# Faster start-up: separate load semaphores, the first batch's stack copies shared between the SP and Pool queues, and paced copies for the second batch

A Trainium2 kernel in raw Bass, reviewed for correctness before it was run.

## The reference

~~~python
import numpy as np
import jax
import jax.numpy as jnp
def _softmax(x, axis=-1):
    return jax.nn.softmax(x, axis=axis)
def _gelu(x):
    return jax.nn.gelu(x, approximate=True)
def _silu(x):
    return jax.nn.silu(x)
def _sigmoid(x):
    return jax.nn.sigmoid(x)
def _layernorm(x, axis=-1, eps=1e-05):
    m = jnp.mean(x, axis=axis, keepdims=True)
    v = jnp.var(x, axis=axis, keepdims=True)
    return (x - m) / jnp.sqrt(v + eps)
def _scatter_add(tgt, idx, src, axis=0):
    return tgt.at[idx].add(src)
def _segment_sum(src, seg, n):
    return jax.ops.segment_sum(src, seg, n)
kernel_name = 'mk_seq_postln_d1_jaxref_r8_bdf2ec'
def setup_inputs(seed: int=0):
    np.random.seed(seed)
    _w = jnp.asarray
    def _L0_attn_setup():
        import jax, jax.numpy as jnp
        import numpy as np
        NUM_HEADS = 16
        FOCUS_FACTOR = 1.6
        HEAD_REGION = {0: 0, 1: 1, 2: 2}
        def _region_multipliers(seq_len: int, num_heads: int, factor: float) -> jnp.ndarray:
            first_end = max(1, seq_len // 3)
            second_end = max(first_end + 1, 2 * seq_len // 3)
            pos = jnp.arange(seq_len)
            regions = [pos < first_end, (pos >= first_end) & (pos < second_end), pos >= second_end]
            mult = np.ones((num_heads, seq_len), dtype=np.float32)
            mult = jnp.asarray(mult)
            for h, r in HEAD_REGION.items():
                if h < num_heads:
                    mult = mult.at[h].set(1.0 + (factor - 1.0) * regions[r].astype(jnp.float32))
            return mult
        key = jax.random.key(seed)
        k1, k2, k3, k4, k5 = jax.random.split(key, 5)
        B, S, D = (2, 256, 128)
        return {'hidden_states': jax.random.normal(k1, (B, S, D), dtype=jnp.float32), 'c_attn_w': jax.random.normal(k2, (D, 3 * D), dtype=jnp.float32) * 0.02, 'c_attn_b': jax.random.normal(k3, (3 * D,), dtype=jnp.float32) * 0.02, 'c_proj_w': jax.random.normal(k4, (D, D), dtype=jnp.float32) * 0.02, 'c_proj_b': jax.random.normal(k5, (D,), dtype=jnp.float32) * 0.02}
    _L0_attn_in = _L0_attn_setup()
    def _L0_ffn_setup():
        import jax, jax.numpy as jnp
        import numpy as np
        import math
        D_IN = 128
        FEATURES = (512, 512, 128)
        BATCH, SEQ = (8, 256)
        def _conn_dense(kernel_bool, x):
            w = jnp.where(kernel_bool, jnp.float32(1.0), jnp.float32(-1.0))
            return x @ w
        key = jax.random.key(seed)
        kx, kk0, kk1, kk2 = jax.random.split(key, 4)
        x = jax.random.normal(kx, (BATCH, SEQ, D_IN), dtype=jnp.float32)
        k0 = jax.random.randint(kk0, (2 * D_IN, FEATURES[0]), 0, 2).astype(jnp.bool_)
        k1 = jax.random.randint(kk1, (FEATURES[0], FEATURES[1]), 0, 2).astype(jnp.bool_)
        k2 = jax.random.randint(kk2, (FEATURES[1], FEATURES[2]), 0, 2).astype(jnp.bool_)
        s0 = jnp.asarray(1.0 / math.sqrt(2 * D_IN), dtype=jnp.float32)
        s1 = jnp.asarray(1.0 / math.sqrt(FEATURES[0]), dtype=jnp.float32)
        s2 = jnp.asarray(1.0 / math.sqrt(FEATURES[1]), dtype=jnp.float32)
        return {'x': x, 'k0': k0, 'k1': k1, 'k2': k2, 's0': s0, 's1': s1, 's2': s2}
    _L0_ffn_in = _L0_ffn_setup()
    _d = {'L0_attn_hidden_states': _L0_attn_in['hidden_states'], 'L0_attn_c_attn_w': _L0_attn_in['c_attn_w'], 'L0_attn_c_attn_b': _L0_attn_in['c_attn_b'], 'L0_attn_c_proj_w': _L0_attn_in['c_proj_w'], 'L0_attn_c_proj_b': _L0_attn_in['c_proj_b'], 'L0_ffn_k0': _L0_ffn_in['k0'], 'L0_ffn_k1': _L0_ffn_in['k1'], 'L0_ffn_k2': _L0_ffn_in['k2'], 'L0_ffn_s0': _L0_ffn_in['s0'], 'L0_ffn_s1': _L0_ffn_in['s1'], 'L0_ffn_s2': _L0_ffn_in['s2']}
    _x0 = _d['L0_attn_hidden_states']
    _d['L0_attn_hidden_states'] = jax.random.normal(jax.random.fold_in(jax.random.key(seed), 1), (16, 512, 128), dtype=_x0.dtype)
    del _x0
    return _d
def reference(L0_attn_hidden_states, L0_attn_c_attn_w, L0_attn_c_attn_b, L0_attn_c_proj_w, L0_attn_c_proj_b, L0_ffn_k0, L0_ffn_k1, L0_ffn_k2, L0_ffn_s0, L0_ffn_s1, L0_ffn_s2):
    def _L0_attn_ref(hidden_states, c_attn_w, c_attn_b, c_proj_w, c_proj_b):
        import jax, jax.numpy as jnp
        import numpy as np
        NUM_HEADS = 16
        FOCUS_FACTOR = 1.6
        HEAD_REGION = {0: 0, 1: 1, 2: 2}
        def _region_multipliers(seq_len: int, num_heads: int, factor: float) -> jnp.ndarray:
            first_end = max(1, seq_len // 3)
            second_end = max(first_end + 1, 2 * seq_len // 3)
            pos = jnp.arange(seq_len)
            regions = [pos < first_end, (pos >= first_end) & (pos < second_end), pos >= second_end]
            mult = np.ones((num_heads, seq_len), dtype=np.float32)
            mult = jnp.asarray(mult)
            for h, r in HEAD_REGION.items():
                if h < num_heads:
                    mult = mult.at[h].set(1.0 + (factor - 1.0) * regions[r].astype(jnp.float32))
            return mult
        B, S, D = hidden_states.shape
        H = NUM_HEADS
        hd = D // H
        qkv = hidden_states @ c_attn_w + c_attn_b
        q, k, v = jnp.split(qkv, 3, axis=-1)
        def _reshape(x):
            return x.reshape(B, S, H, hd).transpose(0, 2, 1, 3)
        q, k, v = (_reshape(q), _reshape(k), _reshape(v))
        scores = jnp.einsum('bhqd,bhkd->bhqk', q, k) / jnp.sqrt(jnp.float32(hd))
        causal = jnp.tril(jnp.ones((S, S), dtype=bool))
        mask_value = jnp.finfo(scores.dtype).min
        scores = jnp.where(causal[None, None], scores, mask_value)
        attn = jax.nn.softmax(scores, axis=-1)
        mult = _region_multipliers(S, H, FOCUS_FACTOR)
        scaled = attn * mult[None, :, None, :]
        scaled = scaled / jnp.sum(scaled, axis=-1, keepdims=True)
        div_heads = jnp.zeros((H,), dtype=bool)
        for h in HEAD_REGION:
            if h < H:
                div_heads = div_heads.at[h].set(True)
        attn = jnp.where(div_heads[None, :, None, None], scaled, attn)
        out = jnp.einsum('bhqk,bhkd->bhqd', attn, v)
        out = out.transpose(0, 2, 1, 3).reshape(B, S, D)
        out = out @ c_proj_w + c_proj_b
        return out
    def _L0_ffn_ref(x, k0, k1, k2, s0, s1, s2):
        import jax, jax.numpy as jnp
        import numpy as np
        import math
        D_IN = 128
        FEATURES = (512, 512, 128)
        BATCH, SEQ = (8, 256)
        def _conn_dense(kernel_bool, x):
            w = jnp.where(kernel_bool, jnp.float32(1.0), jnp.float32(-1.0))
            return x @ w
        h = jnp.concatenate([x, -x], axis=-1)
        h = s0 * _conn_dense(k0, h)
        h = jax.nn.relu(h) * 2
        h = s1 * _conn_dense(k1, h)
        h = jax.nn.relu(h) * 2
        h = s2 * _conn_dense(k2, h)
        return h
    x = L0_attn_hidden_states
    x = _layernorm(x + _L0_attn_ref(x, L0_attn_c_attn_w, L0_attn_c_attn_b, L0_attn_c_proj_w, L0_attn_c_proj_b), axis=-1)
    x = _layernorm(x + _L0_ffn_ref(x, L0_ffn_k0, L0_ffn_k1, L0_ffn_k2, L0_ffn_s0, L0_ffn_s1, L0_ffn_s2), axis=-1)
    return x
_drawn_inputs = setup_inputs
def setup_inputs(seed=0):
    import zlib
    import numpy as np
    out = dict(_drawn_inputs(seed))
    spreads = {}
    factors = {'L0_attn_c_attn_w': 8.0,
     'L0_attn_c_attn_b': 8.0,
     'L0_attn_c_proj_w': 7.335,
     'L0_attn_c_proj_b': 2.841}
    for name, (base, spread) in spreads.items():
        noise = np.random.default_rng([zlib.crc32(name.encode()), seed]).standard_normal(out[name].shape)
        drawn = base * np.exp(spread * noise) if base else spread * noise
        out[name] = jnp.asarray(drawn.astype(out[name].dtype))
    for name, factor in factors.items():
        out[name] = (out[name] * factor).astype(out[name].dtype)
    return out
~~~

## The kernel before

This version passed the check below.

Parts that the change does not touch are left out, as marked.

~~~python
from contextlib import ExitStack
import concourse.bass as bass
from concourse import mybir
F32 = mybir.dt.float32
F32R = mybir.dt.float32r
BF16 = mybir.dt.bfloat16
ALU = mybir.AluOpType
ACT = mybir.ActivationFunctionType
AX = mybir.AxisListType
HEADS = 16
FOCUS = 1.6
EPS = 1e-5
NEG = -3.0e38
PLACES = (
    ("xT", 2, (0, 0), (0, 0)),
    ("ffn1_2", -2, (0, 1), (0, 2)),
    ("ffn1_3", -2, (0, 2), (0, 3)),
    ("q", 2, (0, 3), (0, 4)),
    ("k", 2, (0, 4), (0, 5)),
    ("ffn2T", -2, (0, 5), (0, 7)),
    ("v", 1, (0, 7), (0, 8)),
    ("ffn2", -2, (0, 9), (0, 9)),
# ... lines 23 to 36 left out
PLACES_OF_END = (
# ... lines 38 to 53 left out
BATCH_OF = {what: batch for what, batch, _, _ in PLACES}
FFN2_STEPS = ((0, 5), (0, 5), (0, 6), (0, 6))
FFN2_STEPS_OF_END = ((1, 3), (1, 3), (1, 3), (1, 5))
SPLIT_STEPS = {"x1T": (2, 6), "ffn0_0": (2, 9), "ffn0_1": (3, 0), "ffn0_2": (3, 2), "ffn0_3": (3, 3),
              "ffn1_0": (3, 7), "ffn1_1": (3, 9), "ffn1_2": (0, 3), "ffn1_3": (0, 4)}
LAST_SPLIT_OF_END = (1, 3)
MIDDLE_STEP = (1, 0)
NEGMAX_ROWS = ((3, 5), (1, 2))
LN_STATS = ((1, 8), (2, 1))
LN_VAR = ((1, 9), (2, 2))
LN_STATS_OF_END = ((1, 2), (3, 4))
LN_VAR_OF_END = ((1, 2), (3, 5))
MAX_TWICE = ((0, 1), (0, 3), (0, 5))
MAX_NONE = ((2, 1), (2, 2), (2, 7))
SUM_STEPS = (1, 3, 5, 7)
SUMS_OUT = 8
class At:
    def __init__(self, c):
        self.c = c
    def __add__(self, k):
        return At(self.c + k)
    def times(self, per, plus=0):
        return self.c * per + plus
    def of_parity(self, per, plus=0):
        return self.c // 2 * per + plus
    @property
    def parity(self):
        return self.c % 2
def block_kernel(nc, x, w_qkv, b_qkv, w_proj, b_proj, k0, k1, k2, s0, s1, s2, out):
    B, S, D = x.shape
    H, R = HEADS, D // HEADS
    P = 128
    T = S // P
    F = k0.shape[1]
    FT = F // P
    SCALE = float(R) ** -0.5
    G = 4
    STEPS = 10
    HALF = H // 2
    SLOT, ODD = 16, 25
    MAX_RING = 3
    QK_ROWS, MAX_ROW = 72, 72
    ALL_ROWS = MAX_ROW + 3
    FIRST, LAST = -2, B + 1
# ... lines 98 to 114 left out
    with ExitStack() as ctx:
        def sb(name, shape, dt=F32):
            return ctx.enter_context(nc.sbuf_tensor(name, shape, dt))
        def sem(name):
            return ctx.enter_context(nc.semaphore(name))
        score_ps = ctx.enter_context(nc.psum_tensor("score_ps", [P, 2, S], F32))
        max_ps = ctx.enter_context(nc.psum_tensor("max_ps", [P, MAX_RING, S], F32))
        av_ps = ctx.enter_context(nc.psum_tensor("av_ps", [P, S], F32))
        bank_ps = ctx.enter_context(nc.psum_tensor("bank_ps", [P, 2, S], F32))
# ... lines 124 to 167 left out
        h_lo = [sb(f"h{i}_lo", [P, FT, S], F32R) for i in range(2)]
        res2 = sb("res2", [P, T, D])
        raw0 = e[0][:, 0:2, :].rearrange("p a s -> p (a s)").bitcast(mybir.dt.uint8)[:, 0:2 * F]
        raw1 = e[0][:, 2:4, :].rearrange("p a s -> p (a s)").bitcast(mybir.dt.uint8)[:, 0:FT * F]
        raw2 = e[0][:, 4:5, :].rearrange("p a s -> p (a s)").bitcast(mybir.dt.uint8)[:, 0:FT * D]
        w0_half = e[0][:, 5, :]
        wqk_in = e[1][:, 1, 0:2 * D]
        minus_ones = e[1][:, 0, :].bitcast(BF16)[0:3, 0:S]
        w_loaded = sem("w_loaded")
        ffn_loaded = sem("ffn_loaded")
        consts_step = sem("consts_step")
        consts_ready = sem("consts_ready")
        ones_in = [sem(f"ones{i}_in") for i in range(2)]
        setup_step = sem("setup_step")
        x_loaded = sem("x_loaded")
        xres_loaded = sem("xres_loaded")
        xres_biased = sem("xres_biased")
        bank_full = [sem(f"bank{i}_full") for i in range(2)]
        bank_free = [sem(f"bank{i}_free") for i in range(2)]
        split_step = sem("split_step")
        stacked = [[sem(f"stacked{i}_half{half}") for half in range(2)] for i in range(2)]
        v_ready = sem("v_ready")
        max_scored = sem("max_scored")
        max_taken = sem("max_taken")
        rowmax_step = sem("rowmax_step")
        rowmax_in = [sem(f"rowmax_in{i}") for i in range(2)]
        scored = sem("scored")
        exped = sem("exped")
        masked = sem("masked")
        summed = sem("summed")
        av_out = sem("av_out")
        recip_ready = sem("recip_ready")
        ln_step = [sem(f"ln{i + 1}_step") for i in range(2)]
        rstd_ready = [sem(f"rstd{i + 1}_ready") for i in range(2)]
        split_ready = sem("split_ready")
        stored = sem("stored")
        x_tok = x.rearrange("b (t p) d -> b p t d", p=P)
        out_tok = out.rearrange("b (t p) d -> b p t d", p=P)
        block = ctx.enter_context(nc.Block())
        def run(iteration):
            for n in range(FIRST, LAST + 1):
                iteration(At(n))
        def wait_full(eng, u):
            eng.wait_ge(bank_full[u[0]], u[1])
        def wait_free(eng, u):
            eng.wait_ge(bank_free[u[0]], u[1])
        def max_steps(n, g, t):
            each = [2 if (g_, t_) in MAX_TWICE else 0 if (g_, t_) in MAX_NONE else 1
                    for g_ in range(G) for t_ in range(STEPS)]
            first = sum(each[:STEPS * g + t])
            for i in range(first, first + each[STEPS * g + t]):
                quarter = i // STEPS
                b = n + 1 if quarter else n
                if live(b):
                    yield b, (quarter + 3) % G, i % STEPS
# ... lines 223 to 226 left out
        def res1_of(b):
            return x_in if last_batch(b) else res1
        def split_by_dve(b, what):
            return last_batch(b) or (behind_attention(b + 2) and what == "ffn1_3")
        def split_step_of(n, what):
            return LAST_SPLIT_OF_END if behind_attention(n) and what == "ffn1_3" else SPLIT_STEPS[what]
        def full_slot(b, k):
            return (b.c * 9 + k) % 2
        @block.sync
        def _(sp):
            sp.dma_start(x_in[:], x_tok[0]).then_inc(x_loaded, 16)
            sp.dma_start(wqk_in, w_qkv[:, 0:2 * D]).then_inc(w_loaded, 16)
            sp.dma_start(wv[:], w_qkv[:, 2 * D:3 * D]).then_inc(w_loaded, 16)
            for i in range(2):
                for half in range(2):
                    start = D * i + 64 * half
                    with nc.allow_non_contiguous_dma(reason="64 words"):
                        sp.dma_start(bqk[64 * half:64 * half + 64, i:i + 1],
                                     b_qkv[start:start + 64].rearrange("(h r) -> r h", r=R)).then_inc(w_loaded, 16)
            sp.dma_start(bv[:], b_qkv[2 * D:3 * D].partition_broadcast(P)).then_inc(w_loaded, 16)
            sp.dma_start(bp[:], b_proj.partition_broadcast(P)).then_inc(w_loaded, 16)
            sp.dma_start(wp[:], w_proj).then_inc(w_loaded, 16)
            sp.dma_start(raw0.rearrange("p (a n) -> p a n", a=2),
                         k0.rearrange("(a p) n -> p a n", p=P)).then_inc(ffn_loaded, 16)
            sp.dma_start(raw1.rearrange("p (a n) -> p a n", a=FT),
                         k1.rearrange("(a p) n -> p a n", p=P)).then_inc(ffn_loaded, 16)
            sp.dma_start(raw2.rearrange("p (a n) -> p a n", a=FT),
                         k2.rearrange("(a p) n -> p a n", p=P)).then_inc(ffn_loaded, 16)
            for i, s in enumerate((s0, s1, s2)):
                sp.dma_start(scales[:, i:i + 1], s.partition_broadcast(P)).then_inc(ffn_loaded, 16)
            sp.wait_ge(consts_ready, 1)
            for i in range(2):
                sp.dma_start(stack[i][MAX_ROW:ALL_ROWS, :, 1, :],
                             minus_ones.unsqueeze(1).broadcast_to([3, H, S])).then_inc(ones_in[i], 16)
            def stack_half(b, half, levels=(0, 1, 2)):
                for a in range(3):
                    for c in range(3):
                        row = R * (3 * a + c)
                        if max(a, c) in levels:
                            src = parts[b.parity][64 * half:64 * half + 64, c:3 + a + 1:3 + a - c, :]
                            sp.dma_start(stack[b.parity][row:row + R, HALF * half:HALF * half + HALF, :, :],
                                         src).then_inc(stacked[b.parity][half], 16)
            def store(b):
                sp.wait_ge(ln_step[1], b.times(4, 4))
                sp.dma_start(out_tok[b.times(1)], res2[:]).then_inc(stored, 16)
            def later_half(n):
                b = n + 1
                if not live(b) or (b.c == 0):
                    return
                sp.wait_ge(split_step, b.times(3, 3))
                if live(n + -1):
                    sp.wait_ge(scored, (n + -1).times(G * STEPS, 4 * STEPS))
                stack_half(b, 1)
            def earlier_half(n):
                b = n + 2
                if not live(b):
                    return
                if b.c == 0:
                    wait_free(sp, use_of(b, "q"))
                    wait_free(sp, use_of(b, "k"))
                    stack_half(b, 0, levels=(0,))
                    sp.wait_ge(split_step, 2)
                    stack_half(b, 0, levels=(1,))
                    sp.wait_ge(split_step, 3)
                    stack_half(b, 0, levels=(2,))
                    stack_half(b, 1)
                    return
                sp.wait_ge(split_step, b.times(3, 3))
                if live(n):
                    sp.wait_ge(scored, n.times(G * STEPS, 2 * STEPS))
                stack_half(b, 0)
            def iteration(n):
                later_half(n)
                b = n + 3
                if live(b):
                    wait_full(sp, use_of(b + -1, "xT"))
                    sp.dma_start(x_in[:], x_tok[b.times(1)]).then_inc(x_loaded, 16)
                earlier_half(n)
                if live(n + 1):
                    wait_free(sp, use_of(n + 1, "rowmax0"))
# ... lines 307 to 315 left out
        def _(pool):
            step = 0
            for t, v in ((ident, 0.0), (ident_bf, 0.0), (future, 0.0), (mult, FOCUS)):
                nc.gpsimd.memset(t[:], v).then_inc(consts_step, 1)
                step += 1
            nc.gpsimd.memset(minus_half[:], -0.5).then_inc(consts_step, 1)
            nc.gpsimd.memset(minus_ones, -1.0).then_inc(consts_step, 1)
            step += 2
            pool.wait_ge(consts_step, step)
            for t in (ident, ident_bf):
                nc.gpsimd.affine_select(out=t[:], in_=t[:], compare_op=ALU.not_equal, fill=1.0, base=0,
# ... lines 327 to 333 left out
            for h, base, sign in ((0, first_end - 1, -1), (1, -first_end, 1), (2, -second_end, 1),
                                  (1, second_end - 1, -1)):
                pool.wait_ge(consts_step, step)
                nc.gpsimd.affine_select(out=mult[:, :, h:h + 1], in_=mult[:, :, h:h + 1], compare_op=ALU.is_ge,
                                        fill=1.0, base=base, pattern=[[sign * P, T], [0, 1]],
                                        channel_multiplier=sign).then_inc(consts_step, 1)
                step += 1
            pool.wait_ge(consts_step, step)
            nc.gpsimd.memset(recip[:], 1.0).then_inc(consts_ready, 1)
            pool.wait_ge(consts_ready, 1)
            def split(b, k):
                if k == 0:
                    wait_free(pool, use_of(b, "q"))
                    wait_free(pool, use_of(b, "k"))
                else:
                    pool.wait_ge(split_step, b.times(3, k))
                pt = parts[b.parity]
                if k == 0:
                    ins = nc.gpsimd.tensor_tensor(qk[:], qk[:], pt[:, 0:4:3, :], ALU.subtract)
                else:
                    ins = nc.gpsimd.tensor_tensor(pt[:, 2:6:3, :], qk[:], pt[:, 1:5:3, :], ALU.subtract)
                ins.then_inc(split_step, 1)
            def mask(n, g, k):
                buf = e[g % 2]
# ... lines 358 to 361 left out
                else:
                    halves = buf[:, 8:10, :].rearrange("p h (a c) -> p (h a) c", c=2 * P)
                    after, blocks = 10, (halves[:, :, 0:P],)
                pool.wait_ge(exped, n.times(G * STEPS, STEPS * g + after))
                for ap in blocks:
                    last = nc.gpsimd.affine_select(out=ap, in_=ap, compare_op=ALU.is_ge, fill=0.0, base=0,
                                                   pattern=[[0, 4], [1, P]], channel_multiplier=-1)
                last.then_inc(masked, 1)
            def low_part_by_pool(b, layer, m):
                what, k = f"ffn{layer}_{m}", 1 + FT * layer + m
                hi, whole = h_hi[layer][:, m, :], full[:, full_slot(b, k), :]
                wait_free(pool, use_of(b, what))
                nc.gpsimd.tensor_tensor(h_lo[layer][:, m, :], whole, hi.bitcast(F32),
                                        ALU.subtract).then_inc(split_ready, 1)
            def split_rowmax(b, half):
                m, r = rowmax[:, half], rowmax_rest[:, half]
                hi, mid, lo = (rowmax_parts[:, half, :, i, :] for i in range(3))
                pool.wait_ge(max_taken, b.times(G * STEPS, 2 * STEPS * (half + 1)))
                if b.c > 0:
                    wait_full(pool, use_of(b + -1, f"rowmax{half}"))
                nc.gpsimd.tensor_copy(hi, m).then_inc(rowmax_step, 1)
                pool.wait_ge(rowmax_step, b.times(8, 4 * half + 1))
                nc.gpsimd.tensor_tensor(r, m, hi, ALU.subtract).then_inc(rowmax_step, 1)
                pool.wait_ge(rowmax_step, b.times(8, 4 * half + 2))
                nc.gpsimd.tensor_copy(mid, r).then_inc(rowmax_step, 1)
                pool.wait_ge(rowmax_step, b.times(8, 4 * half + 3))
                nc.gpsimd.tensor_tensor(lo, r, mid, ALU.subtract).then_inc(rowmax_step, 1)
            def normalise_tokens(b, i):
                pool.wait_ge(ln_step[i], b.times(4, 3))
                nc.gpsimd.tensor_tensor(rstd[:, i, :], var_eps[:, i, :], minus_half[:],
                                        ALU.pow).then_inc(rstd_ready[i], 1)
                pool.wait_ge(rstd_ready[i], b.times(2, 1))
                nc.gpsimd.tensor_tensor(shift[:, i, :], neg_mean[:, i, :], rstd[:, i, :],
                                        ALU.mult).then_inc(rstd_ready[i], 1)
                if last_batch(b):
                    return
                pool.wait_ge(rstd_ready[i], b.times(2, 2))
                x = res2 if i else res1_of(b)
                for t in range(T):
# ... lines 401 to 403 left out
            def iteration(n):
# ... lines 405 to 408 left out
                def bias_residual():
                    b = n + -1
                    if live(b):
                        pool.wait_ge(xres_loaded, b.times(16, 16))
                        nc.gpsimd.tensor_tensor(x_res[:], x_res[:], bp[:].unsqueeze(1).broadcast_to([P, T, D]),
                                                ALU.add).then_inc(xres_biased, 1)
# ... lines 415 to 447 left out
                masks(2, 2)
                rowmaxes(0)
                low(0, 1)
                low(0, 2)
                low(0, 3)
                masks(3, 0)
                masks(3, 1)
                low(1, 0)
                masks(3, 2)
            pool.wait_ge(w_loaded, 16 * 9)
            run(iteration)
        @block.scalar
        def _(act):
            act.wait_ge(consts_ready, 1)
            nc.scalar.activation(exp_one[:], ident[0:1, 0:1], ACT.Exp)
            act.wait_ge(w_loaded, 16 * 9)
            def take(u, out_ap, func, **kw):
                wait_full(act, u)
                nc.scalar.activation(out_ap, bank_ps[:, u[0], :], func, **kw).then_inc(bank_free[u[0]], 1)
            def exp(n, g, t):
                act.wait_ge(scored, n.times(G * STEPS, STEPS * g + t + 1))
                if n.c == 0 and g == 0 and t == 0:
                    act.wait_ge(setup_step, 9)
                if t == 0 and not (n.c * G + g < 2):
                    act.wait_ge(summed, n.times(G, g - 1))
                nc.scalar.activation(e[g % 2][:, t, :], score_ps[:, t % 2, :], ACT.Exp,
                                     scale=SCALE).then_inc(exped, 1)
            def sums_out(b, pair):
                act.wait_ge(summed, b.times(G, 2 * pair + 2))
                if pair == 0 and b.c > 0:
                    wait_full(act, use_of(b + -1, "tok_1"))
                nc.scalar.activation(avT[:, pair, :], av_ps[:], ACT.Copy).then_inc(av_out, 1)
            def activation_out(b, k, what, func, **kw):
                hi = x1_hi[:] if what == "x1T" else h_hi[int(what[3])][:, int(what[5]), :]
                u = use_of(b, what)
                wait_full(act, u)
                nc.scalar.activation(hi, bank_ps[:, u[0], :], func, **kw)
                if b.c * 9 + k >= 2:
                    act.wait_ge(split_ready, b.times(9, k - 1))
                take(use_of(b, what), full[:, full_slot(b, k), :], func, **kw)
            def rowmax_rows(b, half):
                wait_free(act, use_of(b, f"rowmax{half}"))
                nc.scalar.dma_start(stack[b.parity][MAX_ROW:ALL_ROWS, HALF * half:HALF * half + HALF, 0, :],
                                    rowmaxT[:]).then_inc(rowmax_in[half], 16)
            def iteration(n):
                for g in range(G):
                    for t in range(STEPS):
# ... lines 495 to 505 left out
                        for what, d, _, step in places(n):
# ... lines 507 to 511 left out
                            if what == "xT":
                                if live(b + -2):
                                    wait_full(act, use_of(b + -2, "v"))
                                take(use_of(b, what), xT[b.parity][:], ACT.Copy)
                            if what in ("q", "k"):
                                i = "qk".index(what)
                                if i == 0 and b.c > 0:
                                    act.wait_ge(split_step, b.times(3))
                                if i == 0 and b.c > 1:
                                    for half in range(2):
                                        act.wait_ge(stacked[b.parity][half], b.of_parity(9 * 16))
                                u = use_of(b, what)
                                wait_full(act, u)
                                nc.scalar.activation(parts[b.parity][:, 3 * i, :], bank_ps[:, u[0], :], ACT.Identity,
                                                     bias=bqk[:, i:i + 1])
                                take(u, qk[:, i, :], ACT.Identity, bias=bqk[:, i:i + 1])
                            if what == "ffn2T":
                                take(use_of(b, what), attnT[:], ACT.Identity, scale=scales2[:, 2:3])
                            if what == "attnT":
                                take(use_of(b, what), attnT[:], ACT.Copy)
                            if what == "x1T":
                                activation_out(b, 0, what, ACT.Copy)
                            if what[:4] == "ffn0":
                                activation_out(b, 1 + int(what[5]), what, ACT.Relu, scale=scales[:, 0:1])
                        if (g, t) == MIDDLE_STEP and live(n + 2):
                            act.wait_ge(split_step, (n + 2).times(3, 1))
                            nc.scalar.activation(parts[n.parity][:, 1:5:3, :], qk[:], ACT.Copy).then_inc(split_step, 1)
            run(iteration)
        @block.vector
        def _(dve):
            nc.vector.memset(av_ps[:], 0.0).then_inc(setup_step, 1)
            for i in range(2):
                nc.vector.memset(vaug[i][:], 0.0).then_inc(setup_step, 1)
            dve.wait_ge(w_loaded, 16 * 9)
            for i in range(2):
                for half in range(2):
                    cols = slice(D * i + 64 * half, D * i + 64 * half + 64)
                    last = nc.vector.tensor_copy(
                        wqk[:, i, 64 * half:64 * half + 64].rearrange("p (r h) -> p r h", r=R),
                        wqk_in[:, cols].rearrange("p (h r) -> p r h", r=R))
            last.then_inc(setup_step, 1)
            dve.wait_ge(consts_ready, 1)
            dve.wait_ge(setup_step, 4)
            for i in range(2):
                nc.vector.memset(vaug[i][:, :, :, R:R + 1], 1.0)
                last = nc.vector.memset(vaug[i][:, :, :, ODD + R:ODD + R + 1], 1.0)
            last.then_inc(setup_step, 1)
            dve.wait_ge(setup_step, 5)
            for i in range(2):
                nc.vector.tensor_copy(vaug[i][:, :, 0:2, R:R + 1], mult[:, :, 0:3:2].unsqueeze(3))
                last = nc.vector.tensor_copy(vaug[i][:, :, 0:1, ODD + R:ODD + R + 1], mult[:, :, 1:2].unsqueeze(3))
            last.then_inc(setup_step, 1)
            dve.wait_ge(ffn_loaded, 16 * 6)
            nc.vector.tensor_scalar(scales2[:], scales[:], 2.0, None, ALU.mult).then_inc(setup_step, 1)
            nc.vector.tensor_scalar(w0_half, raw0[:, F:2 * F], -2.0, None, ALU.mult).then_inc(setup_step, 1)
            dve.wait_ge(setup_step, 8)
            nc.vector.scalar_tensor_tensor(w0[:], raw0[:, 0:F], 2.0, w0_half, ALU.mult, ALU.add)
            nc.vector.tensor_scalar(w1[:].rearrange("p a n -> p (a n)"), raw1, 2.0, -1.0, ALU.mult, ALU.add)
            nc.vector.tensor_scalar(w2[:].rearrange("p a n -> p (a n)"), raw2, 2.0, -1.0, ALU.mult,
                                    ALU.add).then_inc(setup_step, 1)
            wait_free(dve, use_of(At(0), "q"))
            wait_free(dve, use_of(At(0), "k"))
            nc.vector.tensor_tensor(qk[:], qk[:], parts[0][:, 0:4:3, :], ALU.subtract).then_inc(split_step, 1)
            dve.wait_ge(split_step, 2)
            nc.vector.tensor_tensor(parts[0][:, 2:6:3, :], qk[:], parts[0][:, 1:5:3, :],
                                    ALU.subtract).then_inc(split_step, 1)
            def take_max(b, g, t):
                buf = max_ps[:, (STEPS * g + t) % MAX_RING, :]
                half, h = g // 2, G * (g % 2)
                if t == 0 and g % 2 == 0 and b.c > 0:
                    dve.wait_ge(rowmax_step, b.times(8, 4 * half - 4))
                dve.wait_ge(max_scored, b.times(G * STEPS, STEPS * g + t + 1))
                def masked_max(qt, i, col):
                    scored_block = buf[:, col:col + P * (qt + 1)]
                    return nc.vector.tensor_tensor_reduce(
                        out=scored_block, in0=scored_block, in1=future[:, P * (T - 1 - qt):S], scale=1.0, scalar=NEG,
                        op0=ALU.add, op1=ALU.max, accum_out=rowmax[:, half, qt, i:i + 1])
# ... lines 589 to 597 left out
            def take_rowmaxT(b, half):
# ... lines 599 to 604 left out
                src = bank_ps[0:3 * HALF, u[0], :].bitcast(BF16)[:, 0:S]
                nc.vector.tensor_copy(rowmaxT[:], src).then_inc(bank_free[u[0]], 1)
            def take_v(b):
                u = use_of(b, "v")
# ... lines 609 to 625 left out
            def normalise(b, k):
                u = use_of(b, f"tok_{k}")
                wait_full(dve, u)
                src = bank_ps[:, u[0], :].rearrange("p (h c) -> p h c", c=SLOT)
                nc.vector.reciprocal(recip[:, k, :].unsqueeze(2), src[:, :, R:R + 1]).then_inc(recip_ready, 1)
                dve.wait_ge(recip_ready, b.times(2, k + 1))
                nc.vector.tensor_tensor(attn[:, 2 * k:2 * k + 2, :].rearrange("p t (h r) -> p (t h) r", r=R),
# ... lines 633 to 635 left out
            def layernorm_stats(b, i, src):
                wait_free(dve, use_of(b, "ffn2" if i else "proj"))
                for t in range(T):
                    ins = nc.vector.bn_stats(stats[:, t, :], src[:, t, :])
# ... lines 640 to 656 left out
            def low_part(b, k, hi, lo):
                nc.vector.tensor_tensor(lo, full[:, full_slot(b, k), :], hi.bitcast(F32),
                                        ALU.subtract).then_inc(split_ready, 1)
            def iteration(n):
                for g in range(G):
# ... lines 662 to 708 left out
                            layernorm_stats(n + -2, 1, res2)
                        if (g, t) == ln_var[0] and live(n + -1):
                            layernorm_var(n + -1, 0)
                        if (g, t) == ln_var[1] and live(n + -2):
                            layernorm_var(n + -2, 1)
            run(iteration)
        @block.tensor
        def _(pe):
            pe.wait_ge(consts_ready, 1)
            pe.wait_ge(w_loaded, 16 * 9)
            pe.wait_ge(setup_step, 6)
            def claim(u):
                if not (isinstance(u[1], int) and u[1] == 1):
                    pe.wait_ge(bank_free[u[0]], u[1] + -1)
                return bank_ps[:, u[0], :]
            def transposes(u, sources, into=None):
                bank = claim(u)
                for i, src in enumerate(sources):
                    last = nc.tensor.transpose(bank[:, P * i:P * i + P], src, ident[:])
                last.then_inc(bank_full[u[0]], 1)
            def max_scores(b, g, t):
                i = STEPS * g + t
                st, out_ap = stack[b.parity], max_ps[:, i % MAX_RING, :]
                if t == 0 and g % 2 == 0:
                    pe.wait_ge(stacked[b.parity][g // 2], b.of_parity(9 * 16, 9 * 16))
                last_use = i - MAX_RING
                if i < MAX_RING:
                    last_use = max(j - G * STEPS for j in range(G * STEPS) if j % MAX_RING == i)
                if not (b.c == 0 and last_use < 0):
                    pe.wait_ge(max_taken, b.times(G * STEPS, last_use + 1))
                def part(h, qt, col):
                    width = P * (qt + 1)
                    return nc.tensor.matmul(out_ap[:, col:col + width], st[0:QK_ROWS, h, 0, P * qt:P * qt + P],
                                            st[0:QK_ROWS, h, 1, 0:width], start=True, stop=True)
# ... lines 743 to 751 left out
            def scores(n, g, t):
                st, out_ap = stack[n.parity], score_ps[:, t % 2, :]
                if t == 0 and g == 0 and n.c == 0:
                    pe.wait_ge(ones_in[0], 16)
                    pe.wait_ge(ones_in[1], 16)
                if t == 0 and g % 2 == 0:
                    pe.wait_ge(rowmax_in[g // 2], n.times(16, 16))
                if not (n.c == 0 and g == 0 and t < 2):
                    pe.wait_ge(exped, n.times(G * STEPS, STEPS * g + t - 1))
                def part(h, kt, col):
                    width = S - P * kt
# ... lines 763 to 773 left out
            def sums(b, g, kt, order):
                if order == 0:
                    pe.wait_ge(masked, b.times(3 * G, 3 * g + 1))
                    if g == 0:
                        pe.wait_ge(v_ready, b.times(1, 1))
                    if g % 2 == 0 and not (b.c == 0 and g == 0):
                        pe.wait_ge(av_out, b.times(2, g // 2))
                elif order == 1:
                    pe.wait_ge(masked, b.times(3 * G, 3 * g + 2))
                elif order == 3:
                    pe.wait_ge(masked, b.times(3 * G, 3 * g + 3))
                odd = g % 2
                for j in range(G):
# ... lines 787 to 799 left out
            def rowmax_transposes(b, half):
                u = use_of(b, f"rowmax{half}")
                pe.wait_ge(rowmax_step, b.times(8, 4 * half + 4))
                bank = claim(u).bitcast(BF16)
                for qt in range(T):
# ... lines 805 to 807 left out
            def token_transposes(b, k):
                if k == 0:
                    pe.wait_ge(av_out, b.times(2, 2))
                transposes(use_of(b, f"tok_{k}"), [avT[:, pair, P * t:P * t + P]
                                                   for t in (2 * k, 2 * k + 1) for pair in range(2)])
            def ffn(b, what, pairs, splits=()):
                u = use_of(b, what)
                bank = claim(u)
                for i, (w, hi, lo) in enumerate(pairs):
                    if splits:
                        pe.wait_ge(split_ready, b.times(9, splits[i]))
                    nc.tensor.matmul(bank, w, hi, start=(i == 0), stop=False)
                    last = nc.tensor.matmul(bank, w, lo, start=False, stop=(i == len(pairs) - 1))
                last.then_inc(bank_full[u[0]], 1)
            def fill(n, g, t):
                b = n + -2
                for k in range(FT):
                    if (g, t) != (FFN2_STEPS_OF_END if behind_attention(n) else FFN2_STEPS)[k] or not live(b):
                        continue
                    u = use_of(b, "ffn2T")
                    pe.wait_ge(split_ready, b.times(9, 6 + k))
                    if k == 0:
                        claim(u)
# ... lines 831 to 838 left out
            def fill_bank(b, what):
                u = use_of(b, what)
                if what[:6] == "rowmax":
                    rowmax_transposes(b, int(what[6]))
                if what[:4] == "ffn1":
                    m = int(what[5])
                    ffn(b, what, [(w1[:, k, P * m:P * m + P], h_hi[0][:, k, :], h_lo[0][:, k, :])
                                  for k in range(FT)], splits=(2, 3, 4, 5) if m == 0 else ())
                if what == "v":
                    bank = claim(u)
                    wait_free(pe, use_of(b, "xT"))
                    for kt in range(T):
                        last = nc.tensor.matmul(bank[:, P * kt:P * kt + P], xT[b.parity][:, P * kt:P * kt + P],
                                                wv[:], start=True, stop=True)
                    last.then_inc(bank_full[u[0]], 1)
                if what == "xT":
                    pe.wait_ge(x_loaded, b.times(16, 16))
                    transposes(u, [x_in[:, i, :] for i in range(T)])
                if what[:3] == "tok":
                    token_transposes(b, int(what[4]))
                if what in ("q", "k"):
                    bank = claim(u)
                    wait_free(pe, use_of(b, "xT"))
                    nc.tensor.matmul(bank, wqk[:, "qk".index(what), :], xT[b.parity][:],
                                     start=True, stop=True).then_inc(bank_full[u[0]], 1)
                if what == "ffn2":
                    wait_free(pe, use_of(b, "ffn2T"))
                    transposes(u, [attnT[:, P * i:P * i + P] for i in range(T)])
                if what == "attnT":
                    wait_free(pe, use_of(b, "tok_1"))
                    transposes(u, [attn[:, i, :] for i in range(T)])
                if what == "proj":
                    bank = claim(u)
                    wait_free(pe, use_of(b, "attnT"))
                    for i in range(T):
                        last = nc.tensor.matmul(bank[:, P * i:P * i + P], attnT[:, P * i:P * i + P], wp[:],
                                                start=True, stop=True)
                    last.then_inc(bank_full[u[0]], 1)
                if what == "x1T":
                    pe.wait_ge(ln_step[0], b.times(4, 4))
                    transposes(u, [res1_of(b)[:, i, :] for i in range(T)])
                if what[:4] == "ffn0":
                    m = int(what[5])
                    if m == 0 and b.c == 0:
                        pe.wait_ge(setup_step, 9)
                    ffn(b, what, [(w0[:, P * m:P * m + P], x1_hi[:], x1_lo[:])], splits=(1,) if m == 0 else ())
            def iteration(n):
# ... lines 886 to 900 left out
_INS = ["L0_attn_hidden_states", "L0_attn_c_attn_w", "L0_attn_c_attn_b", "L0_attn_c_proj_w", "L0_attn_c_proj_b",
        "L0_ffn_k0", "L0_ffn_k1", "L0_ffn_k2", "L0_ffn_s0", "L0_ffn_s1", "L0_ffn_s2"]
def kernel(**inputs):
# ... lines 904 to 909 left out
    for name in _INS:
        a = _np.ascontiguousarray(inputs[name])
        arrays[f"in_{name}"] = a
        args.append(nc.dram_tensor(f"in_{name}", a.shape, _mybir.dt.from_np(a.dtype), kind="ExternalInput").ap())
    shape = arrays[f"in_{_INS[0]}"].shape
    args.append(nc.dram_tensor("out_x", shape, _mybir.dt.float32, kind="ExternalOutput").ap())
# ... lines 916 to 919 left out
~~~

## The change

The change shortens the time before the first attention scores. The q/k weights and their bias get their own load semaphores, so the tensor engine starts after `consts_ready` and the weight reorder instead of after `consts_ready`, all nine `w_loaded` loads and `setup_step` 6. The first batch's three-way bf16 split is pipelined between q and k. Six of its nine stack copies per half go to the Pool DMA queue. The second batch's copies wait for the Pool copies and then run at most two at a time, so that they do not crowd urgent transfers.

~~~diff
--- before.py
+++ after.py
@@ -64,8 +64,11 @@
 LN_STATS_OF_END = ((1, 2), (3, 4))
 LN_VAR_OF_END = ((1, 2), (3, 5))
 MAX_TWICE = ((0, 1), (0, 3), (0, 5))
 MAX_NONE = ((2, 1), (2, 2), (2, 7))
+COPIES_OF_POOL = ((1, 0), (1, 1), (0, 2), (2, 0), (2, 1), (2, 2))
+POOL_COPIES_FOR = ((0, 0), (0, 1))
+IN_FLIGHT = 2
 SUM_STEPS = (1, 3, 5, 7)
 SUMS_OUT = 8
 class At:
     def __init__(self, c):
@@ -173,8 +176,10 @@
         w0_half = e[0][:, 5, :]
         wqk_in = e[1][:, 1, 0:2 * D]
         minus_ones = e[1][:, 0, :].bitcast(BF16)[0:3, 0:S]
         w_loaded = sem("w_loaded")
+        wqk_loaded = sem("wqk_loaded")
+        bqk_loaded = sem("bqk_loaded")
         ffn_loaded = sem("ffn_loaded")
         consts_step = sem("consts_step")
         consts_ready = sem("consts_ready")
         ones_in = [sem(f"ones{i}_in") for i in range(2)]
@@ -184,9 +189,12 @@
         xres_biased = sem("xres_biased")
         bank_full = [sem(f"bank{i}_full") for i in range(2)]
         bank_free = [sem(f"bank{i}_free") for i in range(2)]
         split_step = sem("split_step")
+        first_rest = sem("first_rest")
+        first_middle = sem("first_middle")
         stacked = [[sem(f"stacked{i}_half{half}") for half in range(2)] for i in range(2)]
+        stacked_by_pool = [[sem(f"stacked{i}_half{half}_by_pool") for half in range(2)] for i in range(2)]
         v_ready = sem("v_ready")
         max_scored = sem("max_scored")
         max_taken = sem("max_taken")
         rowmax_step = sem("rowmax_step")
@@ -206,8 +214,14 @@
         block = ctx.enter_context(nc.Block())
         def run(iteration):
             for n in range(FIRST, LAST + 1):
                 iteration(At(n))
+        def wait_stacked(eng, b, half):
+            by_pool = [c for c, h in POOL_COPIES_FOR if h == half and c % 2 == b.parity]
+            copies = 9 * (b.c // 2 + 1) - len(COPIES_OF_POOL) * len(by_pool)
+            eng.wait_ge(stacked[b.parity][half], 16 * copies)
+            if b.c < 2 and by_pool:
+                eng.wait_ge(stacked_by_pool[b.parity][half], 16 * len(COPIES_OF_POOL))
         def wait_full(eng, u):
             eng.wait_ge(bank_full[u[0]], u[1])
         def wait_free(eng, u):
             eng.wait_ge(bank_free[u[0]], u[1])
@@ -234,16 +248,10 @@
             return (b.c * 9 + k) % 2
         @block.sync
         def _(sp):
             sp.dma_start(x_in[:], x_tok[0]).then_inc(x_loaded, 16)
-            sp.dma_start(wqk_in, w_qkv[:, 0:2 * D]).then_inc(w_loaded, 16)
+            sp.dma_start(wqk_in, w_qkv[:, 0:2 * D]).then_inc(wqk_loaded, 16)
             sp.dma_start(wv[:], w_qkv[:, 2 * D:3 * D]).then_inc(w_loaded, 16)
-            for i in range(2):
-                for half in range(2):
-                    start = D * i + 64 * half
-                    with nc.allow_non_contiguous_dma(reason="64 words"):
-                        sp.dma_start(bqk[64 * half:64 * half + 64, i:i + 1],
-                                     b_qkv[start:start + 64].rearrange("(h r) -> r h", r=R)).then_inc(w_loaded, 16)
             sp.dma_start(bv[:], b_qkv[2 * D:3 * D].partition_broadcast(P)).then_inc(w_loaded, 16)
             sp.dma_start(bp[:], b_proj.partition_broadcast(P)).then_inc(w_loaded, 16)
             sp.dma_start(wp[:], w_proj).then_inc(w_loaded, 16)
             sp.dma_start(raw0.rearrange("p (a n) -> p a n", a=2),
@@ -258,12 +266,17 @@
             for i in range(2):
                 sp.dma_start(stack[i][MAX_ROW:ALL_ROWS, :, 1, :],
                              minus_ones.unsqueeze(1).broadcast_to([3, H, S])).then_inc(ones_in[i], 16)
             def stack_half(b, half, levels=(0, 1, 2)):
+                pool_does = COPIES_OF_POOL if (b.c, half) in POOL_COPIES_FOR else ()
+                issued = 0
                 for a in range(3):
                     for c in range(3):
                         row = R * (3 * a + c)
-                        if max(a, c) in levels:
+                        if max(a, c) in levels and (a, c) not in pool_does:
+                            if b.c == 1 and issued >= IN_FLIGHT:
+                                sp.wait_ge(stacked[b.parity][half], 16 * (issued + 1 - IN_FLIGHT))
+                            issued += 1
                             src = parts[b.parity][64 * half:64 * half + 64, c:3 + a + 1:3 + a - c, :]
                             sp.dma_start(stack[b.parity][row:row + R, HALF * half:HALF * half + HALF, :, :],
                                          src).then_inc(stacked[b.parity][half], 16)
             def store(b):
@@ -273,8 +286,10 @@
                 b = n + 1
                 if not live(b) or (b.c == 0):
                     return
                 sp.wait_ge(split_step, b.times(3, 3))
+                if b.c == 1:
+                    sp.wait_ge(stacked[b.parity][0], 9 * 16)
                 if live(n + -1):
                     sp.wait_ge(scored, (n + -1).times(G * STEPS, 4 * STEPS))
                 stack_half(b, 1)
             def earlier_half(n):
@@ -293,8 +308,10 @@
                     return
                 sp.wait_ge(split_step, b.times(3, 3))
                 if live(n):
                     sp.wait_ge(scored, n.times(G * STEPS, 2 * STEPS))
+                else:
+                    sp.wait_ge(stacked_by_pool[0][1], 16 * len(COPIES_OF_POOL))
                 stack_half(b, 0)
             def iteration(n):
                 later_half(n)
                 b = n + 3
@@ -340,8 +357,20 @@
                 step += 1
             pool.wait_ge(consts_step, step)
             nc.gpsimd.memset(recip[:], 1.0).then_inc(consts_ready, 1)
             pool.wait_ge(consts_ready, 1)
+            def copies(b, half):
+                for a, c in COPIES_OF_POOL:
+                    if b.c == 0 and half == 0:
+                        if max(a, c) == 0:
+                            wait_free(pool, use_of(b, "q"))
+                            wait_free(pool, use_of(b, "k"))
+                        else:
+                            pool.wait_ge(split_step, 1 + max(a, c))
+                    row = R * (3 * a + c)
+                    nc.gpsimd.dma_start(stack[b.parity][row:row + R, HALF * half:HALF * half + HALF, :, :],
+                                        parts[b.parity][64 * half:64 * half + 64, c:3 + a + 1:3 + a - c, :]
+                                        ).then_inc(stacked_by_pool[b.parity][half], 16)
             def split(b, k):
                 if k == 0:
                     wait_free(pool, use_of(b, "q"))
                     wait_free(pool, use_of(b, "k"))
@@ -453,15 +482,23 @@
                 masks(3, 0)
                 masks(3, 1)
                 low(1, 0)
                 masks(3, 2)
-            pool.wait_ge(w_loaded, 16 * 9)
+            copies(At(0), 0)
+            copies(At(0), 1)
+            pool.wait_ge(w_loaded, 16 * 4)
             run(iteration)
         @block.scalar
         def _(act):
+            for i in range(2):
+                for half in range(2):
+                    start = D * i + 64 * half
+                    with nc.allow_non_contiguous_dma(reason="64 words"):
+                        nc.scalar.dma_start(bqk[64 * half:64 * half + 64, i:i + 1],
+                                     b_qkv[start:start + 64].rearrange("(h r) -> r h", r=R)).then_inc(bqk_loaded, 16)
             act.wait_ge(consts_ready, 1)
             nc.scalar.activation(exp_one[:], ident[0:1, 0:1], ACT.Exp)
-            act.wait_ge(w_loaded, 16 * 9)
+            act.wait_ge(bqk_loaded, 16 * 4)
             def take(u, out_ap, func, **kw):
                 wait_full(act, u)
                 nc.scalar.activation(out_ap, bank_ps[:, u[0], :], func, **kw).then_inc(bank_free[u[0]], 1)
             def exp(n, g, t):
@@ -518,9 +555,9 @@
                                 if i == 0 and b.c > 0:
                                     act.wait_ge(split_step, b.times(3))
                                 if i == 0 and b.c > 1:
                                     for half in range(2):
-                                        act.wait_ge(stacked[b.parity][half], b.of_parity(9 * 16))
+                                        wait_stacked(act, b + -2, half)
                                 u = use_of(b, what)
                                 wait_full(act, u)
                                 nc.scalar.activation(parts[b.parity][:, 3 * i, :], bank_ps[:, u[0], :], ACT.Identity,
                                                      bias=bqk[:, i:i + 1])
@@ -532,25 +569,30 @@
                             if what == "x1T":
                                 activation_out(b, 0, what, ACT.Copy)
                             if what[:4] == "ffn0":
                                 activation_out(b, 1 + int(what[5]), what, ACT.Relu, scale=scales[:, 0:1])
-                        if (g, t) == MIDDLE_STEP and live(n + 2):
+                        if (g, t) == MIDDLE_STEP and n.c == FIRST:
+                            act.wait_ge(first_rest, 1)
+                            nc.scalar.activation(parts[0][:, 1, :], qk[:, 0, :], ACT.Copy).then_inc(first_middle, 1)
+                            act.wait_ge(split_step, 1)
+                            nc.scalar.activation(parts[0][:, 4, :], qk[:, 1, :], ACT.Copy).then_inc(split_step, 1)
+                        elif (g, t) == MIDDLE_STEP and live(n + 2):
                             act.wait_ge(split_step, (n + 2).times(3, 1))
                             nc.scalar.activation(parts[n.parity][:, 1:5:3, :], qk[:], ACT.Copy).then_inc(split_step, 1)
             run(iteration)
         @block.vector
         def _(dve):
-            nc.vector.memset(av_ps[:], 0.0).then_inc(setup_step, 1)
-            for i in range(2):
-                nc.vector.memset(vaug[i][:], 0.0).then_inc(setup_step, 1)
-            dve.wait_ge(w_loaded, 16 * 9)
+            dve.wait_ge(wqk_loaded, 16)
             for i in range(2):
                 for half in range(2):
                     cols = slice(D * i + 64 * half, D * i + 64 * half + 64)
                     last = nc.vector.tensor_copy(
                         wqk[:, i, 64 * half:64 * half + 64].rearrange("p (r h) -> p r h", r=R),
                         wqk_in[:, cols].rearrange("p (h r) -> p r h", r=R))
             last.then_inc(setup_step, 1)
+            nc.vector.memset(av_ps[:], 0.0).then_inc(setup_step, 1)
+            for i in range(2):
+                nc.vector.memset(vaug[i][:], 0.0).then_inc(setup_step, 1)
             dve.wait_ge(consts_ready, 1)
             dve.wait_ge(setup_step, 4)
             for i in range(2):
                 nc.vector.memset(vaug[i][:, :, :, R:R + 1], 1.0)
@@ -569,12 +611,15 @@
             nc.vector.tensor_scalar(w1[:].rearrange("p a n -> p (a n)"), raw1, 2.0, -1.0, ALU.mult, ALU.add)
             nc.vector.tensor_scalar(w2[:].rearrange("p a n -> p (a n)"), raw2, 2.0, -1.0, ALU.mult,
                                     ALU.add).then_inc(setup_step, 1)
             wait_free(dve, use_of(At(0), "q"))
+            nc.vector.tensor_tensor(qk[:, 0, :], qk[:, 0, :], parts[0][:, 0, :], ALU.subtract).then_inc(first_rest, 1)
             wait_free(dve, use_of(At(0), "k"))
-            nc.vector.tensor_tensor(qk[:], qk[:], parts[0][:, 0:4:3, :], ALU.subtract).then_inc(split_step, 1)
+            nc.vector.tensor_tensor(qk[:, 1, :], qk[:, 1, :], parts[0][:, 3, :], ALU.subtract).then_inc(split_step, 1)
+            dve.wait_ge(first_middle, 1)
+            nc.vector.tensor_tensor(parts[0][:, 2, :], qk[:, 0, :], parts[0][:, 1, :], ALU.subtract)
             dve.wait_ge(split_step, 2)
-            nc.vector.tensor_tensor(parts[0][:, 2:6:3, :], qk[:], parts[0][:, 1:5:3, :],
+            nc.vector.tensor_tensor(parts[0][:, 5, :], qk[:, 1, :], parts[0][:, 4, :],
                                     ALU.subtract).then_inc(split_step, 1)
             def take_max(b, g, t):
                 buf = max_ps[:, (STEPS * g + t) % MAX_RING, :]
                 half, h = g // 2, G * (g % 2)
@@ -714,10 +759,9 @@
             run(iteration)
         @block.tensor
         def _(pe):
             pe.wait_ge(consts_ready, 1)
-            pe.wait_ge(w_loaded, 16 * 9)
-            pe.wait_ge(setup_step, 6)
+            pe.wait_ge(setup_step, 1)
             def claim(u):
                 if not (isinstance(u[1], int) and u[1] == 1):
                     pe.wait_ge(bank_free[u[0]], u[1] + -1)
                 return bank_ps[:, u[0], :]
@@ -729,9 +773,9 @@
             def max_scores(b, g, t):
                 i = STEPS * g + t
                 st, out_ap = stack[b.parity], max_ps[:, i % MAX_RING, :]
                 if t == 0 and g % 2 == 0:
-                    pe.wait_ge(stacked[b.parity][g // 2], b.of_parity(9 * 16, 9 * 16))
+                    wait_stacked(pe, b, g // 2)
                 last_use = i - MAX_RING
                 if i < MAX_RING:
                     last_use = max(j - G * STEPS for j in range(G * STEPS) if j % MAX_RING == i)
                 if not (b.c == 0 and last_use < 0):
@@ -844,8 +888,10 @@
                     m = int(what[5])
                     ffn(b, what, [(w1[:, k, P * m:P * m + P], h_hi[0][:, k, :], h_lo[0][:, k, :])
                                   for k in range(FT)], splits=(2, 3, 4, 5) if m == 0 else ())
                 if what == "v":
+                    if b.c == 0:
+                        pe.wait_ge(w_loaded, 16 * 4)
                     bank = claim(u)
                     wait_free(pe, use_of(b, "xT"))
                     for kt in range(T):
                         last = nc.tensor.matmul(bank[:, P * kt:P * kt + P], xT[b.parity][:, P * kt:P * kt + P],
~~~

## The check

The check is the build for the chip, then a run in the instruction-level simulator with its race detector on. The run must end, and the outputs must be finite and agree with the reference within bounds. The ways it can end:

A. it passes
B. a data race: two accesses to the same memory (SBUF, PSUM or DRAM) that nothing orders, a PSUM bank conflict among them
C. a semaphore race: a wait that different increments can meet, or an increment or clear that is not ordered with a wait and can change what the wait sees
D. deadlock or hang: instructions wait on each other for ever, whether the build finds the cycle, the simulator stops, or the run times out
E. NaN or inf turns up in an output or on the way
F. wrong values: finite, but they differ from the reference by more than the check allows
G. a read of memory that was never written or still holds another tile's data, or an access out of bounds
H. the build refuses the kernel: no space, an operand or instruction that the hardware rules do not allow, or a check of the builder such as low-precision accumulation
I. the chip stops the program with an error

## The review, before the run

**Load semaphores.** `w_loaded` now counts wv, bv, bp and wp, which is 4 × 16. Pool waits for 64. PE waits for 64 before batch 0's `v`, which precedes every use of `wp`. DVE no longer waits for `w_loaded`, but it should reach `bv` only through `bank_full` of `v`, which PE raises after its wait. `bqk_loaded` counts 4 × 16, and ACT, its only visible reader, waits for 64. `wqk_loaded` is one DMA, waited for in full. Safe.

**`setup_step`.** The wqk copies now give 1, the `av_ps` memset 2, and the two `vaug` memsets 3 and 4. DVE's wait for 4 still holds. PE's wait for 1 covers wqk. PE's use of `av_ps` and `vaug` in `sums` is ordered by `v_ready`, which DVE raises after all of its setup. Every increment comes from DVE in order. Safe.

**First split.**
- DVE writes the q rest and raises `first_rest`. ACT writes part 1 and raises `first_middle`. DVE then writes part 2.
- For k, `split_step` goes 1 (DVE), 2 (ACT), 3 (DVE), each increment behind a wait on the one before.
- The part 2 write has no increment of its own. It precedes the part 5 write on the same engine, and that write raises `split_step` to 3.
- `qk` is rewritten for batch 1 only after `split_step` ≥ 3. Safe.

**Batch 0 copies.** SP keeps (0,0), (0,1) and (1,2). Pool takes the other six, so all nine row groups of each half are written. Slices such as `2:4:1` and `0:6:5` pick the right q and k parts. Pool's wait of `1 + max(a, c)` matches the level it reads. Pool issues these before `run(iteration)`, and nothing that produces `split_step` 1 to 3 needs Pool's later work, so no cycle appears.

**`wait_stacked`.** Batch 0 needs 9 − 6 = 3 copies (48) plus 96 from Pool. Batch 2 needs 18 − 6 = 12 copies, which is 3 + 9. Odd batches need 9 and 18. The ACT guard on reusing `parts` passes `b + -2` and gives the same totals. All of these wait for everything issued so far. Safe.

**Paced copies of batch 1.** This place deserves the least trust:

`if b.c == 1 and issued >= IN_FLIGHT: sp.wait_ge(stacked[b.parity][half], 16 * (issued + 1 - IN_FLIGHT))`

At `issued` = 2, copies 0 and 1 are both in flight on `stacked[1][half]`, and 32 is the full count. SP waits for 16. Either copy can supply that 16, or part of each can. At `issued` = 3 the wait is for 32 of a possible 48, and so on up to 112 of 128 before the ninth copy.

Nothing orders the completions. The Trainium skill's DMA page says that same-queue DMAs complete out of order, and that a wait below the full sum does not tell which transfer landed. Every other DMA wait visible here takes the full outstanding total or follows a chain that leaves one transfer outstanding.

No data depends on this wait, because PE still waits for all 144. The values would therefore be right. A checker of semaphore use can still reject it, since different increments can meet the same wait. With `IN_FLIGHT = 1`, or two alternating semaphores, the wait would be unambiguous. The first such wait comes in SP's iteration n = −1, in `stack_half(b, 0)` for batch 1.

**Other places.** `later_half` waits for 144 on half 0, and the `else` branch waits for all 96 of Pool's half 1; both are full totals. The `else` branch is reached only at n = −1. The Pool DMAs do not cast, and their inner runs are contiguous. DVE's `av_ps` memset can overlap PE work, but in another PSUM bank. The arithmetic is unchanged.

**Doubt.** If the simulator treats one queue's DMAs as completing in order, the paced wait is harmless and the kernel passes.

A 0.37, B 0.06, C 0.48, D 0.03, E 0.01, F 0.01, G 0.01, H 0.02, I 0.01

Forecast: C.

## The result

The version failed with a semaphore race.

~~~text
SemaphoreRace: SP (I-86) waits for semaphore $121 stacked1_half0 >= 16, which can be met by SP (I-83) (incremented it to 16) and also by SP (I-84) (incremented it to 32): on hardware the wait may pass after either.
~~~

## The repair

A later version passed the same check. Against the failing version:

~~~diff
--- before.py
+++ after.py
@@ -61,19 +61,19 @@
 NEGMAX_ROWS = ((3, 5), (1, 2))
 LN_STATS = ((1, 8), (2, 1))
 LN_VAR = ((1, 9), (2, 2))
 LN_STATS_OF_END = ((1, 2), (3, 4))
 LN_VAR_OF_END = ((1, 2), (3, 5))
 MAX_TWICE = ((0, 1), (0, 3), (0, 5))
 MAX_NONE = ((2, 1), (2, 2), (2, 7))
 COPIES_OF_POOL = ((1, 0), (1, 1), (0, 2), (2, 0), (2, 1), (2, 2))
 POOL_COPIES_FOR = ((0, 0), (0, 1))
-IN_FLIGHT = 2
+COPIES_IN_FRONT = 3
 SUM_STEPS = (1, 3, 5, 7)
 SUMS_OUT = 8
 class At:
     def __init__(self, c):
         self.c = c
     def __add__(self, k):
         return At(self.c + k)
     def times(self, per, plus=0):
         return self.c * per + plus
@@ -267,20 +267,20 @@
                 sp.dma_start(stack[i][MAX_ROW:ALL_ROWS, :, 1, :],
                              minus_ones.unsqueeze(1).broadcast_to([3, H, S])).then_inc(ones_in[i], 16)
             def stack_half(b, half, levels=(0, 1, 2)):
                 pool_does = COPIES_OF_POOL if (b.c, half) in POOL_COPIES_FOR else ()
                 issued = 0
                 for a in range(3):
                     for c in range(3):
                         row = R * (3 * a + c)
                         if max(a, c) in levels and (a, c) not in pool_does:
-                            if b.c == 1 and issued >= IN_FLIGHT:
-                                sp.wait_ge(stacked[b.parity][half], 16 * (issued + 1 - IN_FLIGHT))
+                            if b.c == 1 and issued == COPIES_IN_FRONT:
+                                sp.wait_ge(rowmax_in[half], 16)
                             issued += 1
                             src = parts[b.parity][64 * half:64 * half + 64, c:3 + a + 1:3 + a - c, :]
                             sp.dma_start(stack[b.parity][row:row + R, HALF * half:HALF * half + HALF, :, :],
                                          src).then_inc(stacked[b.parity][half], 16)
             def store(b):
                 sp.wait_ge(ln_step[1], b.times(4, 4))
                 sp.dma_start(out_tok[b.times(1)], res2[:]).then_inc(stored, 16)
             def later_half(n):
                 b = n + 1
~~~

## Why

The fault lies in the pacing of batch 1's copies inside `stack_half`:

`if b.c == 1 and issued >= IN_FLIGHT:`
`sp.wait_ge(stacked[b.parity][half], 16 * (issued + 1 - IN_FLIGHT))`

Each copy issued by SP ends in `.then_inc(stacked[b.parity][half], 16)`, so all copies of one half share one semaphore. The first paced call is in SP's iteration n = −1. `earlier_half` has b = n + 2 = 1 there and calls `stack_half(b, 0)`, which uses `stacked[1][0]`, named `stacked1_half0`. No earlier batch of parity 1 exists, so the semaphore starts at 0.

SP issues two copies without any wait. At `issued` = 2, with `IN_FLIGHT = 2`, it waits for 16 × (2 + 1 − 2) = 16. Two increments of 16 are then outstanding, for a full count of 32.

The author's arithmetic means "the first copy is done", but the count only says that sixteen increments arrived. The second copy can supply them as well as the first, because nothing orders the two completions.

The message matches these numbers. The wait is for `stacked1_half0 >= 16`. The increment "to 16" is I-83 and the one "to 32" is I-84. As they are the first and second increments of this semaphore, they are the first and second copies of that half.

The same pattern continues. `issued` = 2 to 8 gives waits for 16, 32, … 112, seven in each half of batch 1, each one copy short of the amount issued. The message names only the first, so the others are shown only by this arithmetic.

The repair changes only this condition, the wait under it and the constant. SP now pauses once per half, at `issued == COPIES_IN_FRONT`, with `sp.wait_ge(rowmax_in[half], 16)`. That semaphore is raised by ACT's `rowmax_rows`, one DMA of 16 per batch and half.

Batch 0's DMA brings it to 16. Batch 1's cannot be in flight yet:
- It follows that half's transposes, which follow `split_rowmax`, which waits for batch 1's `max_taken`.
- `max_taken` follows `max_scores`, which calls `wait_stacked(pe, b, g // 2)` and needs all nine copies of that half.
- SP issues six of those nine only after this wait.

So a single increment can meet the wait, and the race is removed rather than hidden. The waits left on `stacked[1][…]` are for full totals, such as `sp.wait_ge(stacked[b.parity][0], 9 * 16)`.

The repair also changes the pacing. It no longer limits copies to two in flight: three go first, and the other six follow without a pause after batch 0's row maxima have arrived. Whether that is faster is not shown.

The split of batch 0 between SP and Pool, `wait_stacked`, the load semaphores and the pipelined first split are untouched by the repair. They passed the same check with it, so they are not the cause.

A smaller repair would keep the old line with `IN_FLIGHT = 1`. Each wait would then equal the full count issued (not run).

## On a chip

The values should survive on a chip, because the code makes PE, and ACT before it rewrites `parts`, wait for the full total of copies; only the limit of two in flight is lost. By the Trainium skill's page on DMA bandwidth and descriptors, an HWDGE copy on k engines gives 16 − k increments at once; if the instruction carries the 8-row destination and 64-row source as its slowest dimensions, k is 8, so two copies can meet the wait for 16 before any data lands. This rests on the code and that page; no run on a chip is shown.

## The review in hindsight

The review named the right line, the right semaphore and the right trip, SP's iteration n = −1. The deciding step was to set the threshold beside the total issued: "At `issued` = 2, copies 0 and 1 are both in flight on `stacked[1][half]`, and 32 is the full count. SP waits for 16." It then separated harmless values from an ambiguous wait, which led to C rather than F or A.

It left 0.37 on a pass, on the thought that the simulator might treat one queue's DMAs as completing in order. The message shows that the checker does not.

A small gap: it did not work out the number of engines per copy, by which the pacing might hold back nothing at the first wait on a chip. That does not affect the forecast.

## What to carry to other kernels

When a change throttles DMAs by waiting on their own completion semaphore, compare every threshold with the total issued so far. A wait below that total, with more than one of the transfers still in flight, does not say which finished, and here the checker rejected it although no data depended on it. Pace instead on an event that only one increment can satisfy, and trace that the next increment of that semaphore cannot start before the wait is past.
